# A change to a kernel

A Trainium2 kernel in raw Bass for eight cores. Each change is traced through the code before it is run; then its result is given, and at the end why.

## The inputs

From the reference program:

~~~python
kernel_name = 'mk_sandwich_d1_jaxref_r8_15f12c'
~~~

The reference program's inputs, by name, type and shape, before any split over the cores:

~~~text
L0_attn_x: float32 [4, 1024, 128]
L0_attn_Wqkv_w: float32 [384, 128]
L0_attn_Wqkv_b: float32 [384]
L0_attn_gn_w: float32 [128]
L0_attn_gn_b: float32 [128]
L0_attn_out_w: float32 [128, 128]
L0_attn_out_b: float32 [128]
L0_ffn_Wqkv: float32 [6, 128, 3072]
L0_ffn_q_scale: float32 [6, 64]
L0_ffn_k_scale: float32 [6, 64]
L0_ffn_Wo: float32 [6, 1024, 128]
L0_ffn_ln_g: float32 [6, 128]
L0_ffn_ln_b: float32 [6, 128]
L0_ffn_W1: float32 [6, 128, 682]
L0_ffn_b1: float32 [6, 682]
L0_ffn_W2: float32 [6, 341, 128]
L0_ffn_b2: float32 [6, 128]
~~~

## The kernel

This version passes the check below. Parts that the changes do not touch are left out, as marked.

~~~python
from contextlib import ExitStack
import numpy as np
import concourse.bass as bass
# ... lines 4 to 9 stand in the diff
B, S, D = 4, 1024, 128
P = 128
DEPTH = 6
HEADS, DH, WIN = 16, 64, 32
INNER = HEADS * DH
HALF = DH // 2
HID = int(D * 4 * 2 / 3)
HCH = [(c, min(128, HID - c)) for c in range(0, HID, 128)]
# ... lines 18 to 24 stand in the diff
L = TILES * P
HALO = DEPTH * (WIN + 2)
TAIL = L - HALO
# ... lines 28 to 31 left out
QUADS = 4
QH = HEADS // QUADS
QC = QH * DH
UL = TILES * QUADS
UNITS = DEPTH * UL
WINDOWS = P // WIN
GK = 2 * WIN
VC = 2 * (DH + 1)
# ... lines 40 to 46 stand in the diff
FT = max(len(c) for c in CHUNKS) * P
FTT = FT // P
def chunk_slot(f):
    l, c = divmod(f, NCH)
# ... lines 51 to 57 left out
def kernel_program(nc, x, wkv_t, bkv, wq_t, bq, gn_w, gn_b, wo_t, bo,
                   Wqkv, q_scale, k_scale, Wo, ln_g, ln_b, W1, b1, W2, b2,
                   rotary, band, ident_dram, block_in, seam_in, v_dram, out):
    with ExitStack() as ctx:
        def sb(name, shape, dtype=F32):
            return ctx.enter_context(nc.sbuf_tensor(name, shape, dtype))
        def sem(name):
            return ctx.enter_context(nc.semaphore(name))
        def sems(names):
            return [sem(name) for name in names.split()]
        def psum(name, banks):
            return ctx.enter_context(nc.psum_tensor(name, [P, banks * 512], F32))
        low = [psum(f"bank{i}", 1)[:] for i in range(3)]
        pair = psum("bank3_4", 2)
        high = [psum(f"bank{i}", 1)[:] for i in range(5, 8)]
# ... lines 73 to 82 stand in the diff
        resid = sb("resid", [P, ALL_TILES, D])
        ident = sb("ident", [P, P])
        block = sb("block", [P, 2, P])
        half_neg = sb("half_neg", [P, 2 * QH])
        seam = sb("seam", [P, 1])
# ... lines 88 to 91 left out
        bo_sb = sb("bo_sb", [P, D])
# ... lines 93 to 104 left out
        ln_mv = sb("ln_mv", [P, ALL_TILES, 2])
        ln_var = sb("ln_var", [P, ALL_TILES])
        ln_rs = sb("ln_rs", [P, ALL_TILES])
# ... lines 108 to 127 stand in the diff
        rot = rot_memory[:].rearrange("p (r c h d) -> p r c h d", r=ROT_RING, c=2, h=2 * QH)
        q_sb = sb("q_sb", [P, Q_RING, 2, P])
        k_sb = sb("k_sb", [P, QUADS, 2, WIN + L])
        zeros = sb("zeros", [WIN, VC])
        raw = sb("raw", [P, RAW_RING, 2, 2, DH + 1])
# ... lines 133 to 139 stand in the diff
        oT = sb("oT", [P, O_RING, 2 * P])
        fstat = sb("fstat", [P, FTT, 6])
        fmv = sb("fmv", [P, FTT, 2])
        fvar = sb("fvar", [P, FTT])
# ... lines 144 to 151 stand in the diff
        result_sb = xn[:, 0:TILES, :]
# ... lines 153 to 165 stand in the diff
        (a_mean_ps, a_mean, a_sq, a_var_ps, a_var, a_rs, a_scale, a_shift, a_gn) = sems(
            "a_mean_ps a_mean a_sq a_var_ps a_var a_rs a_scale a_shift a_gn")
        a_out_ps, a_out, a_ln2, a_x1, a_xn2, a_xn2T_ps, a_x = sems("a_out_ps a_out a_ln2 a_x1 a_xn2 a_xn2T_ps a_x")
        proj_done, v_done, qkT_done, s_done, pT_done, o_done, oT_done, y_done = sems(
# ... lines 170 to 198 stand in the diff
        def unit(n, lag):
            return n - lag if 0 <= n - lag < UNITS else None
        def parts(u):
            return u // UL, u % UL // QUADS, u % QUADS
        def through(n, lag):
            return min(max(n - lag + 1, 0), UNITS)
        def chunk(n, lag):
            return CHUNK_AT.get(n - lag)
        def result(n, stage):
            return next((c for c, slot in enumerate(RESULT_SLOTS[stage]) if slot == n), None)
        def f_ps(f):
            return F_PS if f < DEPTH * NCH - 1 else SO_PS
        def chunk_columns(f):
            tiles = CHUNKS[f % NCH]
            return tiles[0] * P, len(tiles)
# ... lines 214 to 216 left out
        LOCAL = [range(0, 1), range(1, TILES)]
        blk = ctx.enter_context(nc.Block())
        @blk.sync
        def _(sp):
            def row(v, n):
                return v.rearrange("(a n) -> a n", a=1).broadcast_to([P, n])
            def col(v):
                return v.rearrange("(n a) -> n a", a=1)
# ... lines 225 to 228 left out
            sp.dma_start(ident[:], ident_dram).then_inc(ident_in, 16)
            load_x(1)
            for dst, src in ((wkv_sb[:], wkv_t), (wq_sb[:], wq_t), (bkv_sb[:], row(bkv, 2 * D)), (cols[:, 0:1], col(bq))):
# ... lines 232 to 260 stand in the diff
                    (fcols[:, l % 2, 2:3], col(b2[l])),
                ):
                    sp.dma_start(dst, src).then_inc(ffn_in, 16)
                for side in range(2):
                    for c, (c0, cn) in enumerate(HCH):
                        k = 3 + side * CH + c
                        sp.dma_start(fcols[0:cn, l % 2, k:k + 1],
                                     col(b1[l, side * HID + c0:side * HID + c0 + cn])).then_inc(ffn_in, 16)
            def store_values(u):
                t, j = u % UL // QUADS, u % QUADS
                done, _ = stored(u)
                sp.wait_ge(v_kept, u + 1)
                sp.dma_start(v_dram[j, :, WIN + t * P:WIN + (t + 1) * P, :].rearrange("g n c -> n g c"),
                             raw[:, u % RAW_RING].rearrange("p g c d -> p g (c d)")).then_inc(done, 16)
            def lay_values(u):
                t, j = u % UL // QUADS, u % QUADS
                done, _ = laid(u)
                sp.wait_ge(*stored(u))
                wait(sp, o_done, u - V_RING + 1)
                for g in range(2):
                    keys = bass.AP(tensor=v_dram.tensor, offset=(2 * j + g) * (WIN + L) * VC + t * P * VC,
# ... lines 282 to 311 left out
        def _(dve):
            def ln_stats(tile, call, halves, arrived=None):
# ... lines 314 to 325 left out
                for h, half in enumerate(halves):
                    dve.wait_ge(ln_mv_done, first + h + 1)
                    dve.tensor_scalar(ln_var[:, half[0]:half[-1] + 1], ln_mv[:, half[0]:half[-1] + 1, 1], EPS, None,
                                      ALU.add).then_inc(ln_var_done, 1)
            def ln_scale(dst, tile, call, halves, done):
                for h, half in enumerate(halves):
                    dve.wait_ge(ln_rs_done, LN_CALLS[call] + h + 1)
                    for i in half:
                        last = dve.tensor_scalar(dst(i), tile(i), ln_mv[:, i, 0:1], ln_rs[:, i:i + 1],
                                                 ALU.subtract, ALU.mult)
                    last.then_inc(done, 1)
# ... lines 337 to 357 stand in the diff
            for i in range(ALL_TILES // 2):
# ... lines 359 to 372 stand in the diff
                make_table(0, t)
            dve.wait_ge(a_var_ps, 1)
            dve.tensor_scalar(gstat[:, 1:2], bank[7][:, 0:1], EPS, None, ALU.add).then_inc(a_var, 1)
            dve.wait_ge(a_rs, 1)
            dve.tensor_tensor(gstat[:, 3:4], gstat[:, 2:3], cols[:, 1:2], ALU.mult).then_inc(a_scale, 1)
            dve.wait_ge(a_scale, 1)
            dve.scalar_tensor_tensor(out=gstat[:, 4:5], in0=gstat[:, 3:4], scalar=gstat[:, 0:1],
                                     in1=cols[:, 2:3], op0=ALU.mult, op1=ALU.add).then_inc(a_shift, 1)
# ... lines 381 to 388 left out
            def out_residual(h):
                here = slice(LOCAL[h][0], LOCAL[h][-1] + 1)
# ... lines 391 to 403 left out
            def window(g, step):
                l, t = divmod(g, TILES)
                side = g % 2
                columns = X[:, WIN + t * P:WIN + (t + 1) * P]
                if step == 0:
                    if l == 0:
                        dve.wait_ge(a_x, 1 if t == 0 else 2)
# ... lines 411 to 417 stand in the diff
                    dve.tensor_tensor(xw[:, side, 1], columns, xw[:, side, 0], ALU.subtract).then_inc(xw_ready, 1)
            dve.wait_ge(a_x, 1)
            clear_seam()
# ... lines 421 to 465 left out
            def result_sum(c):
                ln_scale(tile_of(scaled), result_tile(c), ("final", c), [CHUNKS[c]], z_ln)
                here = slice(CHUNKS[c][0], CHUNKS[c][-1] + 1)
                dve.wait_ge(z_ln, c + 1)
                dve.tensor_tensor(result_sb[:, here, :], scaled[:, here, :], resid[:, here, :], ALU.add).then_inc(z_out, 1)
            def write_y(u):
                g = u // QUADS
                c = g % TILES * P
                dve.wait_ge(y_done, g + 1)
                dve.tensor_tensor(Y[0:64, c:c + P], Y_PS[0:64, 0:P], X[0:64, WIN + c:WIN + c + P], ALU.add)
# ... lines 476 to 501 stand in the diff
                tab = tables[:, l % 2, t]
                heads = QK_PS.rearrange("p (s h d) -> p s h d", s=2, h=QH)
                cos_sin = rot[:, r].rearrange("p c (s h) d -> p c s h d", s=2)
                dve.wait_ge(square_done, u + 1)
# ... lines 506 to 516 stand in the diff
                dve.tensor_tensor(heads[:, 0], heads[:, 0],
                                  tab[:, 0, 0, None, :].broadcast_to([P, QH, DH]), ALU.mult).then_inc(qcos_done, 1)
                dve.wait_ge(qcos_done, u + 1)
                dve.tensor_tensor(cos_sin[:, 0, 0], heads[:, 0], cos_sin[:, 1, 0], ALU.add).then_inc(qsum_done, 1)
            def sum_squares(u):
                dve.wait_ge(square_done, u + 1)
                dve.tensor_reduce(sumsq[:, u % ROT_RING, 0, :], square[:], AX.X, ALU.add).then_inc(ssq_done, 1)
                dve.wait_ge(ssq_done, u + 1)
                dve.tensor_scalar(sumsq[:, u % ROT_RING, 1, :], sumsq[:, u % ROT_RING, 0, :], 1e-24, None,
                                  ALU.max).then_inc(floor_done, 1)
            for n in range(SLOTS):
                l_now, _, j_now = parts(n)
                if n < len(steps := (out_stats, out_residual, layers_input)):
# ... lines 530 to 535 stand in the diff
                    write_y(u)
                if (f := chunk(n, 1)) is not None:
                    stats(f)
# ... lines 539 to 552 left out
                if next_window:
                    window(n // QUADS + 1, 0)
                if (u := unit(n, 0)) is not None:
                    rotate(u)
                if next_window:
# ... lines 558 to 568 stand in the diff
                    normalize(f)
# ... lines 570 to 579 stand in the diff
                        for j, s in pieces(n, ROUND_SLOTS):
                            round_weights(l_now + 1, j, s)
                if (c := result(n, "stats")) is not None and c > 0:
# ... lines 583 to 585 left out
        def _(pool):
            def ln_pow(call, halves):
                for h, half in enumerate(halves):
                    here = slice(half[0], half[-1] + 1)
                    pool.wait_ge(ln_var_done, LN_CALLS[call] + h + 1)
# ... lines 591 to 598 stand in the diff
            pool.memset(k_sb[:, :, :, 0:WIN], 0.0).then_inc(memory_set, 1)
            pool.memset(zeros[:], 0.0).then_inc(memory_set, 1)
            pool.memset(raw[:, :, :, :, DH:DH + 1], 1.0).then_inc(memory_set, 1)
# ... lines 602 to 616 stand in the diff
                    ln_pow((calls[n], 1), LOCAL[1:2])
                if (f := chunk(n, 1)) is not None:
                    tiles = chunk_columns(f)[1]
                    pool.wait_ge(eps_done, f + 1)
                    pool.tensor_tensor(frs[:, 0:tiles], fvar[:, 0:tiles], half_neg[:, 0:tiles],
                                       ALU.pow).then_inc(frs_done, 1)
                if (u := unit(n, K_LAG)) is not None:
                    r = u % ROT_RING
                    k_cos, k_sin = (rot[:, r, part, QH:2 * QH, :] for part in range(2))
# ... lines 626 to 638 stand in the diff
                if (u := unit(n, YW_LAG)) is not None and u % UL == QUADS - 1:
                    pool.wait_ge(y_written, u // QUADS + 1)
                    column = Y[:, SEAM:SEAM + 1]
                    pool.tensor_tensor(column, column, seam[:], ALU.mult).then_inc(y_seam, 1)
# ... lines 643 to 645 left out
        def _(act):
# ... lines 647 to 662 left out
            for h in range(2):
                act.activation(xnT[:, 512 * h:512 * h + 512], ctxT[:, 512 * h:512 * h + 512], ACT.Square,
                               bias=gstat[:, 0:1], accum_out=cssq[:, h:h + 1]).then_inc(a_sq, 1)
            act.wait_ge(a_shift, 1)
            for half in LOCAL:
                here = slice(half[0] * P, (half[-1] + 1) * P)
                act.activation(qT[:, here], ctxT[:, here], ACT.Identity,
                               scale=gstat[:, 3:4], bias=gstat[:, 4:5]).then_inc(a_gn, 1)
            def keep_input(h):
                half, w = LOCAL[h], len(LOCAL[h]) * P
                act.wait_ge(a_xn2T_ps, h + 1)
                for side in range(2):
                    rows = slice(64 * side, 64 * side + 64)
                    c = WIN + half[0] * P + side
# ... lines 677 to 690 stand in the diff
                src = f_ps(f)[0][0:cn, k * FT:k * FT + w] if k < 2 else f_ps(f)[0][0:cn, 0:w]
                act.activation(gate[0:cn, k, 0:w], src, ACT.Gelu,
                               bias=fcols[0:cn, l % 2, 3 + CH + k:4 + CH + k]).then_inc(gelu_done, 1)
            def keep_v(u):
                act.wait_ge(v_done, u + 1)
                if u >= RAW_RING:
                    act.wait_ge(*stored(u - RAW_RING))
# ... lines 698 to 705 left out
            def keep_qk(u):
# ... lines 707 to 709 left out
                act.activation(q_sb[:, u % Q_RING], qkT[:, 0:2], ACT.Copy)
                act.activation(k_sb[:, j, :, WIN + t * P:WIN + (t + 1) * P], qkT[:, 2:4], ACT.Copy).then_inc(qk_kept, 1)
            def take_squares(u):
                act.wait_ge(proj_done, u + 1)
# ... lines 714 to 726 stand in the diff
                act.wait_ge(x_ready, (DEPTH - 1) * NCH + c + 1)
                wait(act, z_ps, c - 1)
                for side in range(2):
                    rows = slice(64 * side, 64 * side + 64)
# ... lines 731 to 733 left out
            for n in range(SLOTS):
                if n == 3:
                    keep_input(1)
                if (f := chunk(n, 3)) is not None:
                    gelu(f, 0)
                    gelu(f, 1)
# ... lines 740 to 752 stand in the diff
                    gelu(f, 2)
                if (u := unit(n, EXP_LAG)) is not None:
                    exponentials(u)
                if (u := unit(n, V_LAG)) is not None:
# ... lines 757 to 762 left out
        def _(pe):
# ... lines 764 to 797 left out
            for sums, ready, done in ((csum, a_ctx, a_mean_ps), (cssq, a_sq, a_var_ps)):
# ... lines 799 to 803 left out
                last.then_inc(done, 1)
            for h, half in enumerate(LOCAL):
                pe.wait_ge(a_gn, h + 1)
                for i in half:
                    last = pe.matmul(bank[4 + h][:, (i - half[0]) * D:(i - half[0] + 1) * D], qT[:, i * P:i * P + P],
# ... lines 809 to 818 stand in the diff
                c, tiles = chunk_columns(f)
                l = f // NCH
                pe.wait_ge(y_written, l * TILES + CHUNKS[f % NCH][-1] + 1)
                pe.wait_ge(y_seam, l + 1)
                if f < DEPTH * NCH - 1:
                    wait(pe, hid_done, f * CH)
# ... lines 825 to 828 left out
                last.then_inc(ft_done, 1)
            def to_features(f):
                pe.wait_ge(fnorm_done, f + 1)
                wait(pe, x_ready, f)
                for i in range(chunk_columns(f)[1]):
                    last = pe.transpose(f_ps(f)[1][:, i * P:(i + 1) * P], fnorm[:, i, :], ident[:])
                last.then_inc(fback_done, 1)
# ... lines 836 to 848 stand in the diff
                        last = part(side_ps[:, k * FT:k * FT + n], first + c0, cn)
                    last.then_inc(up_done, 1)
                    return
                pe.wait_ge(gelu_done, f * CH + 2)
                c0, cn = HCH[2]
                part(f_ps(f)[0][:, 0:n], HID + c0, cn)
                part(f_ps(f)[0][:, FT:FT + n], c0, cn).then_inc(up_done, 1)
            def down(f):
                l, n = f // NCH, chunk_columns(f)[1] * P
                pe.wait_ge(hid_done, (f + 1) * CH)
                for k, (c0, cn) in enumerate(HCH):
                    last = pe.matmul(f_ps(f)[1][:, 0:n], w2[0:cn, l % 2, k, :], hidden[0:cn, k, 0:n],
                                     start=(k == 0), stop=(k == CH - 1))
                last.then_inc(down_done, 1)
            def project(u):
                l, t, j = parts(u)
# ... lines 865 to 878 stand in the diff
                wait(pe, pT_kept, u)
                for c in range(2):
                    last = pe.transpose(PT_PS[:, c * P:(c + 1) * P],
# ... lines 882 to 889 stand in the diff
                    last = pe.transpose(QT_PS[:, c * P:c * P + P],
# ... lines 891 to 897 stand in the diff
                pe.wait_ge(qk_kept, u + 1)
                for c in range(2):
                    for w in range(WINDOWS):
# ... lines 901 to 909 stand in the diff
                pe.wait_ge(*laid(u))
                for c in range(2):
                    for w in range(WINDOWS):
                        for g in range(2):
                            rows = slice(GK * g, GK * (g + 1))
# ... lines 915 to 927 left out
            def add_to_y(u):
                l, t, j = parts(u)
                pe.wait_ge(o_kept, u + 1)
                if j == 0:
                    pe.wait_ge(attn_in[l % 2], (l // 2 + 1) * NATTN * 16)
                    wait(pe, y_written, u // QUADS)
                for c in range(2):
                    last = pe.matmul(Y_PS, wo[:, l % 2, 2 * j + c, :], oT[:, u % O_RING, c * P:c * P + P],
# ... lines 936 to 941 stand in the diff
                if (f := chunk(n, 3)) is not None:
                    up(f, 1)
                if (f := chunk(n, 4)) is not None:
# ... lines 945 to 980 left out
def rotary_tables(half):
# ... lines 982 to 984 left out
    freqs = (t[:, None] * inv_freq[None, :]).astype(np.float64)
    base = ((angles + np.float32(0.4 * DH)) / np.float32(1.4 * DH)).astype(np.float64)
    power = ((t - S // 2) / (WIN // 2)).astype(np.float64)
    scale = base[None, :] ** power[:, None]
# ... lines 989 to 1004 stand in the diff
    a = {k: np.ascontiguousarray(v) for k, v in inputs.items()}
    w = a["L0_attn_Wqkv_w"]
    group = np.arange(P) // A_HEAD
# ... lines 1008 to 1032 left out
    v_dram = nc.dram_tensor("v_by_token", (QUADS, 2, WIN + L, VC), F32, kind="Internal").ap()
# ... lines 1034 to 1037 left out
~~~

## The check

Each version is built for the chip and then run in the instruction-level simulator with its race detector on. The run must end, and the outputs must be finite and agree with the reference within bounds. A version can fail by a data race, a semaphore race, a deadlock, NaN or inf, wrong values, a read of memory that it has not written, or a refusal by the build. The simulator fills memory that was never written with NaN and refuses most reads of bytes that still belong to an earlier tile.

## Change 1, to the kernel above

~~~diff
--- before.py
+++ after.py
@@ -4,6 +4,7 @@
 from concourse import mybir
 F32 = mybir.dt.float32
 F32R = mybir.dt.float32r
+BF16 = mybir.dt.bfloat16
 ALU = mybir.AluOpType
 ACT = mybir.ActivationFunctionType
 AX = mybir.AxisListType
@@ -18,7 +19,7 @@
 CH = len(HCH)
 A_HEAD = 4
 EPS = 1e-5
-MASKED = -1e30
+MASKED = -2.0 ** 100
 CORES = 8
 HALVES = CORES // B
 TILES = 5
@@ -40,7 +41,7 @@
 WINDOW_SLOTS = (3, 2, 3, 2, 2)
 K_LAG, V_LAG, QT_LAG, S_LAG, MAX_LAG, EXP_LAG, PT_LAG, O_LAG, NORM_LAG, OT_LAG, Y_LAG, YW_LAG = (
     1, 1, 2, 3, 4, 4, 5, 5, 6, 6, 7, 8)
-RAW_RING, V_RING, ROT_RING, NORM_RING, Q_RING, SCORE_RING, PROB_RING, PT_RING, O_RING = 3, 4, 3, 5, 2, 2, 2, 2, 2
+RAW_RING, V_RING, ROT_RING, NORM_RING, Q_RING, SCORE_RING, PROB_RING, PT_RING, O_RING = 3, 4, 3, 2, 2, 2, 2, 2, 2
 STORE_TURNS = 2
 CHUNKS = [range(0, 2), range(2, 4), range(4, 5)]
 NCH = len(CHUNKS)
@@ -73,10 +74,10 @@
         bank = low + [pair[:, 0:512], pair[:, 512:1024]] + high
         QK_PS, VP_PS, QT_PS, SO_PS, Y_PS, F_PS = bank[0], bank[1], bank[2], bank[3:5], bank[5][:, 0:P], bank[6:8]
         PT_PS, OT_PS = VP_PS[:, QC:2 * QC], QT_PS[:, 0:2 * P]
-        O_AT, MAX_AT = 2 * GK, 2 * GK + VC + 2
+        O_AT = 2 * GK
         both = pair[:].rearrange("p (g n) -> p g n", g=2)
+        score_ps = both[:, :, 0:2 * GK].rearrange("p g (c k) -> p g c k", c=2)
         out_ps = both[:, :, O_AT:O_AT + VC].rearrange("p g (c d) -> p g c d", c=2)
-        rowmax = pair[:, MAX_AT:MAX_AT + QH]
         END_PS = (QK_PS, VP_PS, QT_PS)
         X = sb("X", [P, WIN + L + 1])
         Y = sb("Y", [P, L + 1])
@@ -108,20 +109,21 @@
         csum = sb("csum", [P, 2])
         cssq = sb("cssq", [P, 2])
         gstat = sb("gstat", [P, 5])
-        wqkv = sb("wqkv", [P, QUADS, 3, QC])
-        wqkv_hi = sb("wqkv_hi", [P, 2, QUADS, 3, QC], F32R)
-        wqkv_lo = sb("wqkv_lo", [P, 2, QUADS, 3, QC], F32R)
+        wqk = sb("wqk", [P, QUADS, 2, QC])
+        wqk_hi = sb("wqk_hi", [P, 2, QUADS, 2, QC], F32R)
+        wqk_lo = sb("wqk_lo", [P, 2, QUADS, 2, QC], F32R)
+        wv = sb("wv", [P, 2, QUADS, QC])
         wo = sb("wo", [P, 2, INNER // P, D])
-        scales = sb("scales", [P, 2, 2, DH])
+        scales = sb("scales", [P, 2, 2, 2, DH])
         tables = sb("tables", [P, 2, TILES, 2, 2, DH])
         rotary_sb = sb("rotary_sb", [P, TILES, 2, 2, DH])
-        w1 = sb("w1", [P, 2 * HID])
-        w1_hi = sb("w1_hi", [P, 2, 2 * HID], F32R)
-        w1_lo = sb("w1_lo", [P, 2, 2 * HID], F32R)
+        w1 = sb("w1", [P, 2, 2 * HID])
         w2 = sb("w2", [P, 2, CH, D])
         fcols = sb("fcols", [P, 2, 3 + 2 * CH])
         xw = sb("xw", [P, 2, 2, P], F32R)
-        masks = sb("masks", [P, TILES, GK])
+        band_sb = sb("band_sb", [P, TILES, WINDOWS, GK])
+        masks = sb("masks", [P, TILES, WINDOWS, GK], BF16)
+        one_hot = sb("one_hot", [P, WIN], BF16)
         square = sb("square", [P, 2 * QH, DH])
         sumsq = sb("sumsq", [P, ROT_RING, 2, 2 * QH])
         rnorm = sb("rnorm", [P, NORM_RING, 2 * QH])
@@ -133,7 +135,7 @@
         vs = vs_memory[:].rearrange("p (r w c d) -> p r w c d", r=V_RING, w=WINDOWS, c=2)
         scores = sb("scores", [P, SCORE_RING, QH, GK])
         probs = sb("probs", [P, PROB_RING, QH, GK])
-        nbias = sb("nbias", [P, SCORE_RING, QH])
+        rowmax = sb("rowmax", [P, SCORE_RING, 2, 2])
         rsum = sb("rsum", [P, O_RING, 2, 2])
         pT = sb("pT", [P, PT_RING, 2, P])
         o_sb = sb("o_sb", [P, O_RING, 2, 2, DH])
@@ -144,8 +146,6 @@
         frs = sb("frs", [P, FTT])
         fnorm = sb("fnorm", [P, FTT, P])
         fxn = sb("fxn", [P, FT])
-        fxn_hi = sb("fxn_hi", [P, FT], F32R)
-        fxn_lo = sb("fxn_lo", [P, FT], F32R)
         gate = sb("gate", [P, CH, FT])
         hidden = sb("hidden", [P, CH, FT])
         straight = xnT[:, 0:2 * FT].rearrange("p (a n) -> p a n", a=2)
@@ -153,13 +153,14 @@
         ident_in, kv_in, consts_in, memory_set, out_stored, ffn_in = sems(
             "ident_in kv_in consts_in memory_set out_stored ffn_in")
         x_in = sems("x_in_first x_in_second")
-        wqkv_in = [sem(f"wqkv_in_quad{j}") for j in range(QUADS)]
+        wqk_in = [sem(f"wqk_in_quad{j}") for j in range(QUADS)]
+        wv_in = sems("wv_in_even wv_in_odd")
         attn_in = sems("attn_in_even attn_in_odd")
-        zeros_stored = sem("zeros_stored")
+        zeros_stored, masks_set = sems("zeros_stored masks_set")
         v_stored = [sem(f"v_stored_turn{i}") for i in range(STORE_TURNS)]
         v_laid = [sem(f"v_laid_slot{i}") for i in range(V_RING)]
-        tables_set, w_high, w_split, xw_high, xw_ready, w1_high, w1_split = sems(
-            "tables_set w_high w_split xw_high xw_ready w1_high w1_split")
+        tables_set, w_high, w_split, xw_high, xw_ready = sems(
+            "tables_set w_high w_split xw_high xw_ready")
         ln_parts_done, ln_mv_done, ln_var_done, ln_rs_done = sems("ln_parts_done ln_mv_done ln_var_done ln_rs_done")
         (a_xn, a_xnT_ps, a_xnT, a_kv_ps, a_kv, a_state_ps, a_state, a_q_ps, a_q, a_ctx_ps, a_ctx) = sems(
             "a_xn a_xnT_ps a_xnT a_kv_ps a_kv a_state_ps a_state a_q_ps a_q a_ctx_ps a_ctx")
@@ -170,29 +171,28 @@
             "proj_done v_done qkT_done s_done pT_done o_done oT_done y_done")
         square_done, v_kept, qk_kept, exp_done, o_kept, pT_kept = sems(
             "square_done v_kept qk_kept exp_done o_kept pT_kept")
-        sin_done, rot_done, qcos_done, qsum_done, ssq_done, max_done, nbias_done, rsum_done, norm_done, y_written = sems(
-            "sin_done rot_done qcos_done qsum_done ssq_done max_done nbias_done rsum_done norm_done y_written")
-        floor_done, rnorm_done, ksum_done, kscale_done = sems("floor_done rnorm_done ksum_done kscale_done")
+        sin_done, rot_done, qcos_done, qsum_done, ssq_done, max_done, shift_done, rsum_done, norm_done, y_written = sems(
+            "sin_done rot_done qcos_done qsum_done ssq_done max_done shift_done rsum_done norm_done y_written")
+        floor_done, rnorm_done, ksum_done, scaled_done = sems("floor_done rnorm_done ksum_done scaled_done")
         y_seam, x_seam, x_ready = sems("y_seam x_seam x_ready")
-        ft_done, fstat_done, faggr_done, eps_done, frs_done, fnorm_done, fback_done, fhigh_done, fsplit_done = sems(
-            "ft_done fstat_done faggr_done eps_done frs_done fnorm_done fback_done fhigh_done fsplit_done")
+        ft_done, fstat_done, faggr_done, eps_done, frs_done, fnorm_done, fback_done, fscale_done = sems(
+            "ft_done fstat_done faggr_done eps_done frs_done fnorm_done fback_done fscale_done")
         up_done, gelu_done, hid_done, down_done = sems("up_done gelu_done hid_done down_done")
         z_straight, z_ps, z_ln, z_out = sems("z_straight z_ps z_ln z_out")
         def stored(u):
             return v_stored[u % STORE_TURNS], (u // STORE_TURNS + 1) * 16
         def laid(u):
             return v_laid[u % V_RING], (u // V_RING + 1) * 2 * 16
-        NKV, NCONST, NATTN, NFFN = 4, 8, 3, 6 + 2 * CH
+        NKV, NCONST, NATTN, NFFN = 4, 8, 7, 6 + 2 * CH
         NSET = 5
         WARM_UP = 10
         ATTENTION_AT, FEED_FORWARD_AT, QUADS_AT = 6, 15, 17
-        PIECES = QUADS * 3
-        ROUND_SLOTS = (2, 2, 5, 6, 9, 9, 12, 13, 14, 14, 17, 17)
-        SPLIT_SLOTS = (6, 6, 6, 6, 10, 10, 14, 15, 18, 18, 18, 18)
-        W1_SLOTS = (2, 6)
+        PIECES = QUADS * 2
+        ROUND_SLOTS = (2, 5, 6, 9, 12, 13, 14, 17)
+        SPLIT_SLOTS = (6, 6, 6, 10, 14, 15, 18, 18)
         TABLE_SLOTS = (10, 12, 13, 14, 17)
         def pieces(n, slots):
-            return [divmod(i, 3) for i, slot in enumerate(slots) if slot == n % UL]
+            return [divmod(i, 2) for i, slot in enumerate(slots) if slot == n % UL]
         def wait(eng, semaphore, count):
             if count > 0:
                 eng.wait_ge(semaphore, count)
@@ -232,29 +232,35 @@
                 sp.dma_start(dst, src).then_inc(kv_in, 16)
             for dst, src in (
                 (block[:], block_in), (cols[:, 1:2], col(gn_w)), (cols[:, 2:3], col(gn_b)), (wout_sb[:], wo_t),
-                (bo_sb[:], row(bo, D)), (rotary_sb[:], rotary), (masks[:], band), (seam[:], seam_in),
+                (bo_sb[:], row(bo, D)), (rotary_sb[:], rotary), (band_sb[:], band), (seam[:], seam_in),
             ):
                 sp.dma_start(dst, src).then_inc(consts_in, 16)
             def load_quads(l):
                 for j in range(QUADS):
                     if l > 0:
-                        sp.wait_ge(w_split, (l - 1) * PIECES + (j + 1) * 3)
-                    sp.dma_start(wqkv[:, j], Wqkv[l].rearrange(
-                        "p (s j n) -> p j s n", s=3, j=QUADS)[:, j]).then_inc(wqkv_in[j], 16)
+                        sp.wait_ge(w_split, (l - 1) * PIECES + (j + 1) * 2)
+                    sp.dma_start(wqk[:, j], Wqkv[l].rearrange(
+                        "p (s j n) -> p j s n", s=3, j=QUADS)[:, j, 0:2]).then_inc(wqk_in[j], 16)
+                wait(sp, v_done, (l - 1) * UL)
+                sp.dma_start(wv[:, l % 2], Wqkv[l].rearrange(
+                    "p (s j n) -> p s j n", s=3, j=QUADS)[:, 2]).then_inc(wv_in[l % 2], 16)
             def load_attention(l):
                 wait(sp, y_done, (l - 1) * TILES)
                 wait(sp, tables_set, (l - 1) * TILES)
                 for dst, src in (
                     (wo[:, l % 2], Wo[l].rearrange("(c p) n -> p c n", p=P)),
-                    (scales[:, l % 2, 0, :], row(q_scale[l], DH)),
-                    (scales[:, l % 2, 1, :], row(k_scale[l], DH)),
+                    (scales[:, l % 2, 0, 0, :], row(q_scale[l], DH)),
+                    (scales[:, l % 2, 1, 0, :], row(k_scale[l], DH)),
+                    (scales[:, l % 2, 0, 1, 0:HALF], row(q_scale[l, HALF:DH], HALF)),
+                    (scales[:, l % 2, 0, 1, HALF:DH], row(q_scale[l, 0:HALF], HALF)),
+                    (scales[:, l % 2, 1, 1, 0:HALF], row(k_scale[l, HALF:DH], HALF)),
+                    (scales[:, l % 2, 1, 1, HALF:DH], row(k_scale[l, 0:HALF], HALF)),
                 ):
                     sp.dma_start(dst, src).then_inc(attn_in[l % 2], 16)
             def load_feed_forward(l):
-                wait(sp, w1_split, l)
                 wait(sp, x_ready, (l - 1) * NCH)
                 for dst, src in (
-                    (w1[:], W1[l]),
+                    (w1[:, l % 2], W1[l]),
                     (w2[:, l % 2, 0:CH - 1, :], W2[l, 0:(CH - 1) * P, :].rearrange("(c p) n -> p c n", p=P)),
                     (w2[0:HCH[-1][1], l % 2, CH - 1, :], W2[l, (CH - 1) * P:HID, :]),
                     (fcols[:, l % 2, 0:1], col(ln_g[l])), (fcols[:, l % 2, 1:2], col(ln_b[l])),
@@ -337,21 +343,12 @@
             def tile_of(buffer):
                 return lambda i: buffer[:, i, :]
             def round_weights(l, j, s):
-                dve.wait_ge(wqkv_in[j], (l + 1) * 16)
-                wait(dve, v_done, (l - 1) * UL)
-                dve.tensor_copy(wqkv_hi[:, l % 2, j, s], wqkv[:, j, s]).then_inc(w_high, 1)
-            def round_w1(l):
-                dve.wait_ge(ffn_in, (l + 1) * NFFN * 16)
-                wait(dve, up_done, (l - 1) * NCH * CH)
-                dve.tensor_copy(w1_hi[:, l % 2], w1[:]).then_inc(w1_high, 1)
-            def split_w1(l):
-                dve.wait_ge(w1_high, l + 1)
-                dve.tensor_tensor(w1_lo[:, l % 2], w1[:], w1_hi[:, l % 2], ALU.subtract).then_inc(w1_split, 1)
+                dve.wait_ge(wqk_in[j], (l + 1) * 16)
+                wait(dve, proj_done, (l - 1) * UL)
+                dve.tensor_copy(wqk_hi[:, l % 2, j, s], wqk[:, j, s]).then_inc(w_high, 1)
             def make_table(l, t):
                 dve.wait_ge(attn_in[l % 2], (l // 2 + 1) * NATTN * 16)
-                dve.tensor_tensor(tables[:, l % 2, t], rotary_sb[:, t],
-                                  scales[:, l % 2, :, None, :].broadcast_to([P, 2, 2, DH]),
-                                  ALU.mult).then_inc(tables_set, 1)
+                dve.tensor_tensor(tables[:, l % 2, t], rotary_sb[:, t], scales[:, l % 2], ALU.mult).then_inc(tables_set, 1)
             ln_stats(tile_of(resid), "x", WHOLE, x_in)
             ln_scale(tile_of(xn), tile_of(resid), "x", WHOLE, a_xn)
             dve.wait_ge(kv_in, NKV * 16)
@@ -359,14 +356,20 @@
                 dve.wait_ge(a_kv_ps, i + 1)
                 dve.tensor_tensor(kv[:, 2 * i:2 * i + 2, :], bank[2 + i][:].rearrange("p (t n) -> p t n", t=2),
                                   bkv_sb[:, None, :].broadcast_to([P, 2, 2 * D]), ALU.add).then_inc(a_kv, 1)
-            for s in range(3):
+            for s in range(2):
                 round_weights(0, 0, s)
             dve.wait_ge(consts_in, NCONST * 16)
+            dve.wait_ge(ident_in, 16)
             dve.wait_ge(a_state_ps, 1)
             dve.tensor_tensor(state[:], bank[6][:, 0:P], block[:, 0, :], ALU.mult).then_inc(a_state, 1)
             for j in range(1, QUADS):
-                for s in range(3):
+                for s in range(2):
                     round_weights(0, j, s)
+            dve.tensor_copy(masks[:], band_sb[:])
+            for g in range(2):
+                rows = slice(GK * g, GK * (g + 1))
+                last = dve.tensor_copy(one_hot[rows], ident[rows, GK * g:GK * g + WIN])
+            last.then_inc(masks_set, 1)
             dve.wait_ge(a_mean_ps, 1)
             dve.tensor_scalar(gstat[:, 0:1], bank[7][:, 0:1], -1.0, None, ALU.mult).then_inc(a_mean, 1)
             for t in range(TILES):
@@ -411,7 +414,7 @@
                     else:
                         dve.wait_ge(x_ready, (l - 1) * NCH + chunk_of_tile(t) + 1)
                     dve.wait_ge(x_seam, l + 1)
-                    wait(dve, v_done, (g - 1) * QUADS)
+                    wait(dve, proj_done, (g - 1) * QUADS)
                     dve.tensor_copy(xw[:, side, 0], columns).then_inc(xw_high, 1)
                 else:
                     dve.wait_ge(xw_high, g + 1)
@@ -476,26 +479,28 @@
                 dve.tensor_tensor(Y[64:128, c + 1:c + 1 + P], Y_PS[64:128, 0:P],
                                   X[64:128, WIN + c + 1:WIN + c + 1 + P], ALU.add).then_inc(y_written, 1)
             def find_max(u):
-                t, r = u % UL // QUADS, u % SCORE_RING
                 dve.wait_ge(s_done, u + 1)
                 wait(dve, o_done, through(u + S_LAG, O_LAG))
+                dve.tensor_reduce(rowmax[:, u % SCORE_RING], score_ps, AX.X, ALU.max).then_inc(max_done, 1)
+            def subtract_max(u):
+                r = u % SCORE_RING
                 wait(dve, exp_done, u - SCORE_RING + 1)
-                for h in range(QH):
-                    last = dve.tensor_tensor_reduce(
-                        scores[:, r, h, :], SO_PS[h % 2][:, (h // 2) * GK:(h // 2 + 1) * GK], masks[:, t, :],
-                        1.0, -3e38, ALU.add, ALU.max, rowmax[:, h:h + 1])
-                last.then_inc(max_done, 1)
                 dve.wait_ge(max_done, u + 1)
-                dve.scalar_tensor_tensor(out=nbias[:, r], in0=rowmax, scalar=-1.0, in1=rnorm[:, u % NORM_RING, 0:QH],
-                                         op0=ALU.mult, op1=ALU.mult).then_inc(nbias_done, 1)
+                dve.tensor_tensor(scores[:, r].rearrange("p (c g) k -> p g c k", c=2), score_ps,
+                                  rowmax[:, r, :, :, None].broadcast_to([P, 2, 2, GK]),
+                                  ALU.subtract).then_inc(shift_done, 1)
+            def invert_sums(u):
+                dve.wait_ge(o_done, u + 1)
+                wait(dve, norm_done, u - O_RING + 1)
+                dve.reciprocal(rsum[:, u % O_RING], out_ps[:, :, :, DH]).then_inc(rsum_done, 1)
             def normalize_out(u):
                 r = u % O_RING
-                dve.wait_ge(o_done, u + 1)
-                dve.reciprocal(rsum[:, r], out_ps[:, :, :, DH]).then_inc(rsum_done, 1)
                 wait(dve, oT_done, u - O_RING + 1)
                 dve.wait_ge(rsum_done, u + 1)
                 dve.tensor_tensor(o_sb[:, r].rearrange("p c g d -> p g c d"), out_ps[:, :, :, 0:DH],
                                   rsum[:, r, :, :, None].broadcast_to([P, 2, 2, DH]), ALU.mult).then_inc(norm_done, 1)
+            def halves(heads):
+                return heads.rearrange("p s h (a d) -> p s h a d", a=2)
             def rotate(u):
                 l, t, j = parts(u)
                 r = u % ROT_RING
@@ -506,11 +511,8 @@
                 if t == 0:
                     dve.wait_ge(tables_set, (l + 1) * TILES)
                 wait(dve, qkT_done, u - ROT_RING + 1)
-                for a in range(2):
-                    here, there = slice(a * HALF, (a + 1) * HALF), slice((1 - a) * HALF, (2 - a) * HALF)
-                    last = dve.tensor_tensor(cos_sin[:, 1, :, :, there], heads[:, :, :, here],
-                                             tab[:, :, 1, None, here].broadcast_to([P, 2, QH, HALF]), ALU.mult)
-                last.then_inc(sin_done, 1)
+                dve.tensor_tensor(halves(cos_sin[:, 1]), halves(heads)[:, :, :, ::-1],
+                                  halves(tab[:, :, 1, None, :].broadcast_to([P, 2, QH, DH])), ALU.mult).then_inc(sin_done, 1)
                 dve.tensor_tensor(cos_sin[:, 0, 1], heads[:, 1],
                                   tab[:, 1, 0, None, :].broadcast_to([P, QH, DH]), ALU.mult).then_inc(rot_done, 1)
                 dve.wait_ge(sin_done, u + 1)
@@ -530,6 +532,10 @@
                     steps[n](1)
                 if (u := unit(n, MAX_LAG)) is not None:
                     find_max(u)
+                if (u := unit(n, NORM_LAG)) is not None:
+                    invert_sums(u)
+                if (u := unit(n, MAX_LAG)) is not None:
+                    subtract_max(u)
                 if (u := unit(n, NORM_LAG)) is not None:
                     normalize_out(u)
                 if (u := unit(n, YW_LAG)) is not None and u % QUADS == QUADS - 1 and u < UNITS - 1:
@@ -558,11 +564,6 @@
                     window(n // QUADS + 1, 1)
                 if (u := unit(n, 0)) is not None:
                     sum_squares(u)
-                if (f := chunk(n, 2)) is not None:
-                    w = chunk_columns(f)[1] * P
-                    dve.wait_ge(fhigh_done, f + 1)
-                    dve.tensor_tensor(fxn_lo[:, 0:w], fxn[:, 0:w], fxn_hi[:, 0:w],
-                                      ALU.subtract).then_inc(fsplit_done, 1)
                 if n == RESULT_SLOTS["sum"][0]:
                     result_sum(0)
                 if (f := chunk(n, 1)) is not None:
@@ -570,10 +571,6 @@
                 if (f := chunk(n, 3)) is not None:
                     gated(f, 2)
                 if n < UNITS:
-                    if n % UL == W1_SLOTS[0]:
-                        round_w1(l_now)
-                    if n % UL == W1_SLOTS[1]:
-                        split_w1(l_now)
                     if l_now + 1 < DEPTH:
                         if n % UL in TABLE_SLOTS:
                             make_table(l_now + 1, TABLE_SLOTS.index(n % UL))
@@ -591,8 +588,8 @@
                     pool.tensor_tensor(ln_rs[:, here], ln_var[:, here], half_neg[:, 0:len(half)],
                                        ALU.pow).then_inc(ln_rs_done, 1)
             def split_weights(l, j, s):
-                pool.wait_ge(w_high, l * PIECES + j * 3 + s + 1)
-                pool.tensor_tensor(wqkv_lo[:, l % 2, j, s], wqkv[:, j, s], wqkv_hi[:, l % 2, j, s],
+                pool.wait_ge(w_high, l * PIECES + j * 2 + s + 1)
+                pool.tensor_tensor(wqk_lo[:, l % 2, j, s], wqk[:, j, s], wqk_hi[:, l % 2, j, s],
                                    ALU.subtract).then_inc(w_split, 1)
             pool.memset(half_neg[:], -0.5).then_inc(memory_set, 1)
             pool.memset(X[:, 0:WIN + 1], 0.0).then_inc(memory_set, 1)
@@ -602,15 +599,15 @@
             pool.wait_ge(memory_set, NSET)
             ln_pow("x", WHOLE)
             for j in range(2):
-                for s in range(3):
+                for s in range(2):
                     split_weights(0, j, s)
             pool.wait_ge(a_var, 1)
             pool.tensor_tensor(gstat[:, 2:3], gstat[:, 1:2], half_neg[:, 0:1], ALU.pow).then_inc(a_rs, 1)
-            for s in range(3):
+            for s in range(2):
                 split_weights(0, 2, s)
             ln_pow(("out", 0), LOCAL[0:1])
             ln_pow(("x1", 0), LOCAL[0:1])
-            for s in range(3):
+            for s in range(2):
                 split_weights(0, 3, s)
             for n in range(SLOTS):
                 if n < len(calls := ("out", "x1")):
@@ -626,13 +623,15 @@
                     pool.wait_ge(rot_done, u + 1)
                     pool.tensor_tensor(k_cos, k_cos, k_sin, ALU.add).then_inc(ksum_done, 1)
                     pool.wait_ge(floor_done, u + 1)
-                    wait(pool, exp_done, u - NORM_RING + 1)
+                    wait(pool, scaled_done, u - NORM_RING + 1)
                     pool.tensor_tensor(rnorm[:, u % NORM_RING, :], sumsq[:, r, 1, :], half_neg[:, 0:2 * QH],
                                        ALU.pow).then_inc(rnorm_done, 1)
                     pool.wait_ge(rnorm_done, u + 1)
                     pool.wait_ge(ksum_done, u + 1)
-                    pool.tensor_tensor(k_cos, k_cos, rnorm[:, u % NORM_RING, QH:2 * QH, None].broadcast_to([P, QH, DH]),
-                                       ALU.mult).then_inc(kscale_done, 1)
+                    pool.wait_ge(qsum_done, u + 1)
+                    pool.tensor_tensor(rot[:, r, 0], rot[:, r, 0],
+                                       rnorm[:, u % NORM_RING, :, None].broadcast_to([P, 2 * QH, DH]),
+                                       ALU.mult).then_inc(scaled_done, 1)
                 if n < UNITS - UL:
                     for j, s in pieces(n, SPLIT_SLOTS):
                         split_weights(n // UL + 1, j, s)
@@ -677,14 +676,12 @@
                     last = act.activation(X[rows, c:c + w], F_PS[h][rows, 0:w], ACT.Copy)
                 last.then_inc(a_x, 1)
             keep_input(0)
-            def scale_normal(f, dst):
+            def scale_normal(f):
                 l, w = f // NCH, chunk_columns(f)[1] * P
                 act.wait_ge(ffn_in, (l + 1) * NFFN * 16)
                 act.wait_ge(fback_done, f + 1)
-                done = act.activation(dst[:, 0:w], f_ps(f)[1][:, 0:w], ACT.Identity, scale=fcols[:, l % 2, 0:1],
-                                      bias=fcols[:, l % 2, 1:2])
-                if dst is fxn:
-                    done.then_inc(fhigh_done, 1)
+                act.activation(fxn[:, 0:w], f_ps(f)[1][:, 0:w], ACT.Identity, scale=fcols[:, l % 2, 0:1],
+                               bias=fcols[:, l % 2, 1:2]).then_inc(fscale_done, 1)
             def gelu(f, k):
                 l, (c0, cn), w = f // NCH, HCH[k], chunk_columns(f)[1] * P
                 act.wait_ge(up_done, f * CH + (1 if k < 2 else CH))
@@ -714,13 +711,9 @@
                 wait(act, ssq_done, u)
                 act.activation(square[:].rearrange("p h d -> p (h d)"), QK_PS, ACT.Square).then_inc(square_done, 1)
             def exponentials(u):
-                act.wait_ge(nbias_done, u + 1)
+                act.wait_ge(shift_done, u + 1)
                 wait(act, pT_done, u - PROB_RING + 1)
-                for h in range(QH):
-                    last = act.activation(probs[:, u % PROB_RING, h, :], scores[:, u % SCORE_RING, h, :], ACT.Exp,
-                                          bias=nbias[:, u % SCORE_RING, h:h + 1],
-                                          scale=rnorm[:, u % NORM_RING, h:h + 1])
-                last.then_inc(exp_done, 1)
+                act.activation(probs[:, u % PROB_RING], scores[:, u % SCORE_RING], ACT.Exp).then_inc(exp_done, 1)
             def straighten(c):
                 c0, tiles = chunk_columns(c)
                 w = tiles * P
@@ -740,13 +733,11 @@
                 if (u := unit(n, 0)) is not None:
                     take_squares(u)
                 if n < UNITS and (f := chunk(n, 2)) is not None:
-                    scale_normal(f, fxn_hi)
+                    scale_normal(f)
                 if (u := unit(n, PT_LAG)) is not None:
                     keep_pT(u)
-                if (f := chunk(n, 2)) is not None:
-                    if n >= UNITS:
-                        scale_normal(f, fxn_hi)
-                    scale_normal(f, fxn)
+                if n >= UNITS and (f := chunk(n, 2)) is not None:
+                    scale_normal(f)
                 if (u := unit(n, QT_LAG)) is not None:
                     keep_qk(u)
                 if (f := chunk(n, 3)) is not None:
@@ -809,10 +800,9 @@
                                      wout_sb[:], start=True, stop=True)
                 last.then_inc(a_out_ps, 1)
             transposes(xn, 0, LOCAL[0], F_PS[0], a_xn2, a_xn2T_ps)
-            def split_product(dst, g, l, j, columns):
-                for i, (part, w) in enumerate(((0, wqkv_hi), (0, wqkv_lo), (1, wqkv_hi))):
-                    last = pe.matmul(dst, xw[:, g % 2, part, :],
-                                     w[:, l % 2, j, columns].rearrange("p a n -> p (a n)"),
+            def split_product(dst, g, l, j):
+                for i, (part, w) in enumerate(((0, wqk_hi), (0, wqk_lo), (1, wqk_hi))):
+                    last = pe.matmul(dst, xw[:, g % 2, part, :], w[:, l % 2, j].rearrange("p a n -> p (a n)"),
                                      start=(i == 0), stop=(i == 2))
                 return last
             def to_tokens(f):
@@ -836,13 +826,10 @@
             def up(f, step):
                 l, n = f // NCH, chunk_columns(f)[1] * P
                 def part(dst, c, cn):
-                    for i, (w, side) in enumerate(((w1_hi, fxn_hi), (w1_lo, fxn_hi), (w1_hi, fxn_lo))):
-                        last = pe.matmul(dst[0:cn], w[:, l % 2, c:c + cn], side[:, 0:n], start=(i == 0), stop=(i == 2))
-                    return last
+                    return pe.matmul(dst[0:cn], w1[:, l % 2, c:c + cn], fxn[:, 0:n], start=True, stop=True)
                 if step < 2:
                     if step == 0:
-                        pe.wait_ge(fsplit_done, f + 1)
-                        pe.wait_ge(w1_split, l + 1)
+                        pe.wait_ge(fscale_done, f + 1)
                     side_ps, first = ((f_ps(f)[0], HID), (f_ps(f)[1], 0))[step]
                     for k in range(2):
                         c0, cn = HCH[k]
@@ -865,14 +852,17 @@
                 if j == 0:
                     pe.wait_ge(xw_ready, u // QUADS + 1)
                 if t == 0:
-                    pe.wait_ge(w_split, l * PIECES + (j + 1) * 3)
+                    pe.wait_ge(w_split, l * PIECES + (j + 1) * 2)
                 wait(pe, qsum_done, u)
-                split_product(QK_PS, u // QUADS, l, j, slice(0, 2)).then_inc(proj_done, 1)
+                split_product(QK_PS, u // QUADS, l, j).then_inc(proj_done, 1)
             def project_v(u, n):
                 l, t, j = parts(u)
                 wait(pe, pT_kept, through(n, PT_LAG))
                 wait(pe, v_kept, u)
-                split_product(VP_PS[:, 0:QC], u // QUADS, l, j, slice(2, 3)).then_inc(v_done, 1)
+                if t == 0 and j == 0:
+                    pe.wait_ge(wv_in[l % 2], (l // 2 + 1) * 16)
+                pe.matmul(VP_PS[:, 0:QC], X[:, WIN + t * P:WIN + (t + 1) * P], wv[:, l % 2, j],
+                          start=True, stop=True).then_inc(v_done, 1)
             def transpose_probs(u, n):
                 pe.wait_ge(exp_done, u + 1)
                 wait(pe, v_kept, through(n - 1, V_LAG))
@@ -882,8 +872,7 @@
                                         probs[:, u % PROB_RING, 2 * c:2 * c + 2].rearrange("p h k -> p (h k)"), ident[:])
                 last.then_inc(pT_done, 1)
             def transpose_qk(u, n):
-                pe.wait_ge(kscale_done, u + 1)
-                pe.wait_ge(qsum_done, u + 1)
+                pe.wait_ge(scaled_done, u + 1)
                 wait(pe, qk_kept, u)
                 wait(pe, o_kept, through(n - 1, OT_LAG))
                 for c in range(4):
@@ -891,7 +880,7 @@
                                         rot[:, u % ROT_RING, 0, 2 * c:2 * c + 2].rearrange("p h d -> p (h d)"), ident[:])
                 last.then_inc(qkT_done, 1)
             def free_scores(n):
-                wait(pe, nbias_done, through(n - 1, S_LAG))
+                wait(pe, shift_done, through(n - 1, S_LAG))
                 wait(pe, norm_done, through(n - 1, O_LAG))
             def score(u):
                 l, t, j = parts(u)
@@ -901,9 +890,10 @@
                         for g in range(2):
                             rows = slice(GK * g, GK * (g + 1))
                             keys = t * P + w * WIN
-                            last = pe.matmul(SO_PS[g][w * WIN:(w + 1) * WIN, c * GK:(c + 1) * GK],
-                                             q_sb[rows, u % Q_RING, c, w * WIN:(w + 1) * WIN],
-                                             k_sb[rows, j, c, keys:keys + GK], start=True, stop=True)
+                            block_ps = SO_PS[g][w * WIN:(w + 1) * WIN, c * GK:(c + 1) * GK]
+                            pe.matmul(block_ps, one_hot[rows], masks[rows, t, w], start=True, stop=False)
+                            last = pe.matmul(block_ps, q_sb[rows, u % Q_RING, c, w * WIN:(w + 1) * WIN],
+                                             k_sb[rows, j, c, keys:keys + GK], start=False, stop=True)
                 last.then_inc(s_done, 1)
             def attend(u):
                 pe.wait_ge(pT_kept, u + 1)
@@ -936,6 +926,7 @@
                                      start=(j == 0 and c == 0), stop=(j == QUADS - 1 and c == 1))
                 if j == QUADS - 1:
                     last.then_inc(y_done, 1)
+            pe.wait_ge(masks_set, 1)
             for n in range(SLOTS):
                 if (u := unit(n, 0)) is not None:
                     project(u)
@@ -989,16 +980,19 @@
     tab = np.zeros((L, 2, 2, DH), np.float64)
     for side, s in enumerate((scale * 8.0, 1.0 / scale)):
         tab[:, side, 0, :HALF] = tab[:, side, 0, HALF:] = np.cos(freqs) * s
-        tab[:, side, 1, :HALF] = np.sin(freqs) * s
-        tab[:, side, 1, HALF:] = -np.sin(freqs) * s
+        tab[:, side, 1, :HALF] = -np.sin(freqs) * s
+        tab[:, side, 1, HALF:] = np.sin(freqs) * s
     return np.ascontiguousarray(tab.reshape(TILES, P, 2, 2, DH).transpose(1, 0, 2, 3, 4)).astype(np.float32)
 def band_masks(half):
-    q = np.arange(P)[:, None, None] + P * np.arange(TILES)[None, :, None]
-    k = (np.arange(P) // WIN * WIN)[:, None, None] + P * np.arange(TILES)[None, :, None] + np.arange(GK) - WIN
+    block = WIN * np.arange(TILES * WINDOWS)[None, :, None]
+    q = block + np.arange(WIN)[:, None, None]
+    k = block - WIN + np.arange(GK)
     seen = (k <= q) & (k >= q - WIN) & (k >= 0)
     if half == 0:
         seen &= (k >= SEAM) | (q < SEAM)
-    return np.where(seen, np.float32(0), np.float32(MASKED)).astype(np.float32)
+    rows = np.zeros((2, GK, TILES, WINDOWS, GK), np.float32)
+    rows[:, 0:WIN] = np.where(seen, np.float32(0), np.float32(MASKED)).reshape(WIN, TILES, WINDOWS, GK)
+    return rows.reshape(P, TILES, WINDOWS, GK)
 def kernel(**inputs):
     import concourse.bacc as bacc
     from concourse.bass_utils import run_bass_kernel_spmd
~~~

### Trace

1. Hunks in diff order.
   - Constants: BF16 added, MASKED = -2^100, NORM_RING 5→2.
   - PSUM views: `score_ps` added, `rowmax` moves to SBUF.
   - Weights: `wqk`, `wqk_hi/lo` lose the V third. `wv` is fp32 with two layers, and `w1` is fp32 with two layers, no hi/lo.
   - `scales` gains a dimension. `band_sb`, bf16 `masks` and `one_hot` are new.
   - Semaphores: `w1_high`, `w1_split`, `fhigh_done`, `fsplit_done`, `nbias_done`, `kscale_done` go. `wv_in`, `masks_set`, `shift_done`, `scaled_done`, `fscale_done` come.
   - NATTN is 7, PIECES is 8, slot tuples have 8 entries.
   - SP: `load_quads` adds wv, `load_attention` loads six scale rows, `load_feed_forward` loses its `w1_split` wait.
   - DVE: w1 rounding goes, mask building comes, softmax maximum and subtraction split, sin product becomes one instruction.
   - Pool: one multiply scales q and k.
   - ACT: single `scale_normal`, single Exp.
   - PE: fp32 V, fp32 up product, mask matmul before each score.
   - Host: sin signs and mask layout.

2. Mask arithmetic. `one_hot[rows]` is `ident[rows, GK*g:GK*g+WIN]`: for g=1, rows 64..95 form an identity and rows 96..127 are zero. `masks` rows 0..31 of each half hold values, the rest zeros. The product is the mask of query w*32+i. -2^100 is exact in bf16. The diagonal k=q is always seen, so each maximum is finite and a masked entry becomes Exp(about -2^100)=0. Values hold.

3. Do the start flags hurt? Each block issues start=True then start=False on the same quadrant w and bank g. The Trainium skill's PSUM page says that `first_mm` clears bits over bank × quadrant and keeps the data. The c=0 group is finished when c=1 clears, and the second matmul adds on its own 64 columns. g=0 and g=1, different row tiles, write banks 3 and 4. Sound.

4. Who writes masks before PE reads? DVE waits `consts_in` 128 and `ident_in` 16, copies, and increments `masks_set`; PE has `pe.wait_ge(masks_set, 1)` before the loop. DVE is in order, so the last copy covers the others. Closed.

5. Banks 3 and 4 under the new softmax. DVE slot n runs find_max(n-4), invert_sums(n-6), subtract_max(n-4), normalize_out(n-6). PE `free_scores(n)` waits `shift_done` ≥ n-3 and `norm_done` ≥ n-5, so units n-4 and n-6 are finished. At n=10 those are 7 and 5, covering units 6 and 4. find_max(6) waits `o_done` through(9,5)=5, covering unit 4. `scores` reuse waits `exp_done` u-1; `rsum` reuse waits `norm_done` u-1. Head order h=2c+g matches "(c g) k". Closed.

6. Query scaling. Pool waits `rnorm_done`, `ksum_done` and `qsum_done`, then multiplies all 8 heads, and PE transposes after `scaled_done`. The ring of 2 is reused after `scaled_done` ≥ u-1. Exp no longer needs the scale. Closed.

7. Sin product. Destination first half = head second half × tab first half, now -sin with scale[HALF:]. Before it was -sin at tab second half with scale[HALF:]: equal. Are the patterns legal? Source: (s h)=8 step 64, a step -32, d. Output merges fully. The table is s, h step 0, (a d). Each fits three free dimensions after merging. The printed lines do not show how the builder merges, so a little build risk stays. NATTN = 1 + 6 = 7 agrees.

8. V path. PE `project_v` reads X directly. `project` on the same queue earlier waited `xw_ready`, which follows `x_ready` (in layer 0 `a_x`) and `x_seam`. X of that tile is rewritten only after the feed-forward chunk, which follows `y_written`, itself after attend and so after v_done. wv[l%2] waits `v_done` ≥ (l-1)*20, and `wv_in` is split by parity, so load l follows the read of load l-2. For l=2 that wait is 20. If SP sits at slot 17 of layer 0, PE must reach slot 20 meanwhile; keep_v(18) needs stored(15) and attend(15) needs laid(15). The SP loop lines are left out, so whether those are issued first is undecided there.

9. Weight counters. Reload of quad j waits `w_split` (l-1)*8+2(j+1), PE waits l*8+2(j+1), and split waits l*8+2j+s+1. Eight slots each. Consistent.

10. Feed-forward data. `up` waits `fscale_done`, and ACT's `scale_normal` waited `ffn_in` (l+1)*NFFN*16 first, so w1 arrival is ordered through ACT if that wait means layer l. `w1[:, l%2]` overwrite waits `x_ready` (l-1)*NCH, so layer l-2 is finished. Memory reuse is safe.

11. Does that `ffn_in` wait still mean layer l? `ffn_in` is a single semaphore, unlike `attn_in` and `wv_in`. NFFN = 6+2*3 = 12, so layer 0 totals 192 and layer 1 totals 384. The old load had `wait(sp, w1_split, l)`: for l=1 it needed `w1_split` ≥ 1, after `w1_high`, after DVE's `ffn_in` ≥ 192. So no layer 1 increment could be issued before layer 0 had been seen complete. The diff removes both that wait and the early DVE waiter at slot 2.

12. What replaces it? `wait(sp, x_ready, (l-1)*NCH)`. For l=1 the count is 0 and `wait` emits nothing. Layer 1's twelve DMAs can thus be issued before ACT's wait for 192 has passed, and that wait can be met by a mixture. For l=2, `x_ready` ≥ 3 proves only that layer 0's feed-forward ended, so `ffn_in` ≥ 192 was seen; the wait for 384 has no protection from layer 2's increments.

13. Could another edge close it? FEED_FORWARD_AT is 15. Chunk 0 of layer 0 needs tiles 0 and 1, unit 7 written at slot 7+8=15, so `scale_normal(0)`, the first printed `ffn_in` waiter, comes after slot 15. SP's waits up to that load, `v_kept`, `stored` and `o_done`, follow the attention units and none follows an `ffn_in` wait of the current layer. The Trainium skill's DMA page states that completion is not FIFO per issuing engine and that two DMAs in flight sharing one semaphore can fill each other's counts. Nothing printed orders the later increments after the wait.

14. Weighing. The missing order on `ffn_in` exists at every layer boundary and does not need unlucky timing for an ordering check. The SP stall in step 8 and the pattern merge in step 7 are only possible. The forecast is a semaphore race on `ffn_in`: the wait for layer l can be met by layer l+1's load.

Verdict before the run: it fails with a semaphore race (chance of passing: 14 in 100).

### Result

The version failed with a semaphore race.

~~~text
SemaphoreRace: Activation (I-6391) waits for semaphore $105 ffn_in >= 192, which can be met by SP (I-81) (incremented it to 48), SP (I-82) (incremented it to 64), SP (I-83) (incremented it to 80), SP (I-84) (incremented it to 96), SP (I-85) (incremented it to 112), SP (I-86) (incremented it to 128), SP (I-87) (incremented it to 144), SP (I-88) (incremented it to 160), SP (I-89) (incremented it to 176), SP (I-90) (incremented it to 192) and also by SP (I-83) (incremented it to 80), SP (I-84) (incremented it to 96), SP (I-85) (incremented it to 112), SP (I-86) (incremented it to 128), SP (I-87) (incremented it to 144), SP (I-88) (incremented it to 160), SP (I-89) (incremented it to 176), SP (I-90) (incremented it to 192), SP (I-198) (incremented it to 208), SP (I-199) (incremented it to 224): on hardware the wait may pass after either.
~~~

## Trying a fix

Steps 11 and 12 found it: ACT's `ffn_in >= 192` is layer 0's wait in `scale_normal`; SP I-198 and I-199 (208, 224) are layer 1's loads, standing in for I-81 and I-82. Splitting `ffn_in` by parity keeps the early load; `x_ready` then orders each reuse.

~~~diff
--- before.py
+++ after.py
@@ -151,10 +151,11 @@
         straight = xnT[:, 0:2 * FT].rearrange("p (a n) -> p a n", a=2)
         result_sb = xn[:, 0:TILES, :]
-        ident_in, kv_in, consts_in, memory_set, out_stored, ffn_in = sems(
-            "ident_in kv_in consts_in memory_set out_stored ffn_in")
+        ident_in, kv_in, consts_in, memory_set, out_stored = sems(
+            "ident_in kv_in consts_in memory_set out_stored")
         x_in = sems("x_in_first x_in_second")
         wqk_in = [sem(f"wqk_in_quad{j}") for j in range(QUADS)]
         wv_in = sems("wv_in_even wv_in_odd")
         attn_in = sems("attn_in_even attn_in_odd")
+        ffn_in = sems("ffn_in_even ffn_in_odd")
         zeros_stored, masks_set = sems("zeros_stored masks_set")
         v_stored = [sem(f"v_stored_turn{i}") for i in range(STORE_TURNS)]
@@ -267,10 +268,10 @@
                     (fcols[:, l % 2, 2:3], col(b2[l])),
                 ):
-                    sp.dma_start(dst, src).then_inc(ffn_in, 16)
+                    sp.dma_start(dst, src).then_inc(ffn_in[l % 2], 16)
                 for side in range(2):
                     for c, (c0, cn) in enumerate(HCH):
                         k = 3 + side * CH + c
                         sp.dma_start(fcols[0:cn, l % 2, k:k + 1],
-                                     col(b1[l, side * HID + c0:side * HID + c0 + cn])).then_inc(ffn_in, 16)
+                                     col(b1[l, side * HID + c0:side * HID + c0 + cn])).then_inc(ffn_in[l % 2], 16)
             def store_values(u):
                 t, j = u % UL // QUADS, u % QUADS
@@ -679,5 +680,5 @@
             def scale_normal(f):
                 l, w = f // NCH, chunk_columns(f)[1] * P
-                act.wait_ge(ffn_in, (l + 1) * NFFN * 16)
+                act.wait_ge(ffn_in[l % 2], (l // 2 + 1) * NFFN * 16)
                 act.wait_ge(fback_done, f + 1)
                 act.activation(fxn[:, 0:w], f_ps(f)[1][:, 0:w], ACT.Identity, scale=fcols[:, l % 2, 0:1],
~~~

Layer l shares its semaphore only with l-2, and its load waits for `x_ready` at (l-1)*NCH, after every `scale_normal` wait of l-2. Counts are 192, 384 and 576 on each parity. No SP wait is added, so no new deadlock edge appears. One more semaphore is used. A left-out use of `ffn_in` would break the build, and another race or a pattern refusal may have been hidden, but the other printed counts hold. Chance of passing: 82 in 100.

The patched version passed the check.

The pass confirms that one count per parity removes the race the detector reported. Each semaphore in fact serves three layers, 0, 2 and 4 or 1, 3 and 5, so layer l shares it with every layer of its parity and not only with l-2; the wait on `x_ready` puts a load after all the earlier ones. The patch cures the fault: it adds no SP wait, gives up none of the change and keeps layer 1's early load, at the price of one more semaphore. No left-out line that is built can still use `ffn_in` as a single semaphore. No printed place shows another such slip to mend. The patched version was not run on a chip.

## Why change 1 failed

The deciding rule is in the message and in the Trainium skill's DMA page: with two DMAs in flight on one semaphore, the later one's completions can fill the count that a wait expects of the earlier one.

Before the change, `round_w1` waited for the layer's full `ffn_in`, and `w1_split` carried that order to SP before the next load. A chip would be harmed by this wait only if ACT could read `fcols`, or PE `w1`, before layer 0's bytes land. That was not run.

The trace in hindsight. The forecast was right, by the real cause. Steps 11 and 12 decided it, and both hold: NFFN is 6 + 2·3 = 12, and `x_ready` ≥ 3 is the right count for l=2.

Steps 8 and 13 leaned on the left-out SP loop. Step 13 inferred that nothing there orders the loads, and the message bears it out for layer 0. The stall asked about in step 8 is not met: the patched version keeps the `v_done` wait and ends its run. The pattern doubt in step 7 is settled too, since the failing version reached the detector and the patched version keeps the sin product and passes.

To carry over. When a change turns a single staging buffer into two layers and drops the wait that guarded its reload, check whether that wait also kept the next load's DMA increments off the shared semaphore until the current layer's count had been seen.
